# A change to a kernel

A Trainium2 kernel in raw Bass. Each change is traced through the code before it is run; then its result is given, and at the end why.

## The inputs

From the reference program:

~~~python
kernel_name = 'mk_adaln_attn_ffn_d1_seqx_r8_79da38'
~~~

The reference program's inputs, by name, type and shape:

~~~text
x: float32 [8, 128, 512]
itok_Bx16_0_63: int32 [8, 16]
itok_B_207_1644: int32 [8]
itok_B_1_14: int32 [8]
L0_cond_Wq: float32 [4096, 512]
L0_cond_Wk: float32 [1024, 512]
L0_cond_Wv: float32 [1024, 512]
L0_cond_Wo: float32 [512, 4096]
L0_cond_q_norm_w: float32 [128]
L0_cond_k_norm_w: float32 [128]
L0_cond_k_cache: float32 [64, 32, 8, 128]
L0_cond_v_cache: float32 [64, 32, 8, 128]
L0_attn_w_gate: float32 [1376, 512]
L0_attn_w_up: float32 [1376, 512]
L0_attn_w_down: float32 [512, 1376]
L0_cond2_weight: float32 [16, 512, 512]
L0_ffn_packed_w: int32 [131072]
L0_ffn_packed_b: int32 [256]
L0_ffn_scale_w: float32 []
L0_ffn_scale_b: float32 []
~~~

## The kernel

This version passes the check below. Parts that the changes do not touch are left out, as marked.

~~~python
from contextlib import ExitStack
import concourse.bass as bass
from concourse import mybir
F32 = mybir.dt.float32
F32R = mybir.dt.float32r
BF16 = mybir.dt.bfloat16
I32 = mybir.dt.int32
U32 = mybir.dt.uint32
U16 = mybir.dt.uint16
ALU = mybir.AluOpType
ACT = mybir.ActivationFunctionType
P = 128
B, S, DM = 8, 128, 512
D, HQ, HK = 128, 32, 8
REP = HQ // HK
PAGES, PSIZE, NPP = 64, 32, 16
L = NPP * PSIZE
KEYS = L + S
HALF = KEYS // 2
NK = DM // P
NC = L // P
NJ = KEYS // P
GQ = REP * D
GW = GQ + 2 * D
STEPS = HK * B
EPS = 1e-6
SOFTMAX_SCALE = float(D) ** -0.5
NEG = -1e30
FI = 1376
DROP = FI // 2
FCH = [(i * P, min(P, FI - i * P)) for i in range((FI + P - 1) // P)]
BANKS3 = [(0, 512), (512, 512), (1024, FI - 1024)]
ROUND = 1.5 * 2.0 ** 23
TWO_PI = (6.28125, 0.0019350051879882812, 3.0199157663446503e-07)
PI = 3.141592653589793
UNPACKED = 7
LINKS = 1 + (1 + 3 * 15) + 4 + (1 + 3 * 16) + 4 + 5
SINES_READY = 3 + 2 * 7
MASK_READY = SINES_READY + 1
PI_IN = 3.1415925
C_ID, C_INV, C_PART, C_LANE, C_KEY, C_ALL = 0, 128, 192, 193, 194, 194 + L
def live(s):
    return not isinstance(s, int) or 0 <= s < STEPS
def wait(eng, sem, n):
    if not isinstance(n, int) or n > 0:
        eng.wait_ge(sem, n)
def at_most(n):
    return min(n, STEPS) if isinstance(n, int) else n
def product3(pe, out, left, right, start, stop):
    pe.matmul(out, left[0], right[0], start=start, stop=False)
    pe.matmul(out, left[0], right[1], start=False, stop=False)
    return pe.matmul(out, left[1], right[0], start=False, stop=stop)
def adaln_attn_ffn(nc, xt, xn, lens, pages, ids, wqkv, wo, qw, kw, kc, vc, wg, wu, wd, wa, pw, pb, scales,
                   consts, out):
    with ExitStack() as whole:
        def semaphore(name):
            return whole.enter_context(nc.semaphore(name))
        def tensors(stack):
            return lambda name, shape, dt=F32: stack.enter_context(nc.sbuf_tensor(name, shape, dt))
        sb = tensors(whole)
# ... lines 61 to 63 left out
        const_in = semaphore("const_in")
        xt_in = semaphore("xt_in")
        w_in = semaphore("w_in")
        wo_in = semaphore("wo_in")
        k_in = [semaphore(f"k_in{n}") for n in range(2)]
        v_in = [semaphore(f"v_in{n}") for n in range(4)]
        xt_hi_done = semaphore("xt_hi_done")
        w_hi_done = semaphore("w_hi_done")
        w_lo_done = semaphore("w_lo_done")
        wo_hi_done = semaphore("wo_hi_done")
        wo_lo_done = semaphore("wo_lo_done")
        setup_dve = semaphore("setup_dve")
        setup_pool = semaphore("setup_pool")
        sines_done = semaphore("sines_done")
        held = semaphore("held")
        idx_ready = semaphore("idx_ready")
        q_projected = semaphore("q_projected")
        kv_projected = semaphore("kv_projected")
        q_copied = semaphore("q_copied")
        kv_copied = semaphore("kv_copied")
        squares_done = semaphore("squares_done")
        eps_added = semaphore("eps_added")
        rstd_done = semaphore("rstd_done")
        rope_parts = semaphore("rope_parts")
        rope_done = semaphore("rope_done")
        kc_turned = semaphore("kc_turned")
        q_turned = semaphore("q_turned")
        kn_turned = semaphore("kn_turned")
        kc_hi_done = semaphore("kc_hi_done")
        q_hi_done = semaphore("q_hi_done")
        kn_hi_done = semaphore("kn_hi_done")
        kc_lo_done = semaphore("kc_lo_done")
        q_lo_done = semaphore("q_lo_done")
        kn_lo_done = semaphore("kn_lo_done")
        scored = [semaphore(f"scored{h}") for h in range(REP)]
        max_done = [semaphore(f"max_done{h}") for h in range(REP)]
        shift_done = [semaphore(f"shift_done{h}") for h in range(REP)]
        exp_done = [semaphore(f"exp_done{h}") for h in range(REP)]
        recip_done = semaphore("recip_done")
        probs_done = semaphore("probs_done")
        p_turned = [semaphore(f"p_turned{j}") for j in range(NJ)]
        p_copied = [semaphore(f"p_copied{j}") for j in range(NJ)]
        valued = semaphore("valued")
        o_hi_done = semaphore("o_hi_done")
        o_lo_done = semaphore("o_lo_done")
        o_projected = semaphore("o_projected")
        acc_added = semaphore("acc_added")
        with ExitStack() as phase1:
            sb = tensors(phase1)
            ps = lambda name, n: phase1.enter_context(nc.psum_tensor(name, [P, n], F32))
            proj_ps = ps("proj_ps", 512)
            turn_ps = [ps("turn_ps0", 512), ps("turn_ps1", 512)]
            score_ps = [ps("score_ps0", 1024), ps("score_ps1", 1024)]
            value_ps = ps("value_ps", 512)
# ... lines 118 to 122 left out
            wo_raw = sb("wo_raw", [P, REP, DM])
# ... lines 124 to 128 left out
            ka = sb("ka", [P, B, D])
            kb = sb("kb", [P, B, D])
            kg = sb("kg", [P, 2, NC, D])
            vt = sb("vt", [P, 4, NJ, D])
            qk = sb("qk", [P, REP + 1, D])
            rot = sb("rot", [P, REP + 1, D])
            rot_b = sb("rot_b", [P, REP + 1, D])
            kt_hi = sb("kt_hi", [P, KEYS], F32R)
            kt_lo = sb("kt_lo", [P, KEYS], F32R)
            qt_hi = sb("qt_hi", [P, GQ], F32R)
            qt_lo = sb("qt_lo", [P, GQ], F32R)
            probs = sb("probs", [P, 2, REP, KEYS])
            pt = sb("pt", [P, NJ, GQ])
            ot_hi = sb("ot_hi", [P, GQ], F32R)
            ot_lo = sb("ot_lo", [P, GQ], F32R)
            ss = sb("ss", [P, REP + 1])
# ... lines 145 to 147 left out
            rstd = sb("rstd", [P, 2, REP + 1])
            row_max = sb("row_max", [P, REP])
            shift = sb("shift", [P, REP])
# ... lines 151 to 153 left out
            pages_i = sb("pages_i", [P, B * NC], I32)
            idx = sb("idx", [P, B * NC], U32)
            x_raw = probs[:, :, :, :].rearrange("p a h k -> p (a h k)")[:, 0:B * NK * S]
            angle, turns, sines, cosines = (pt[:, i, :].rearrange("p (b f) -> p b f", b=B) for i in range(4))
            squared = sb("squared", [P, REP + 1, D])
            pos = sb("pos", [P, B])
            lens_f = sb("lens_f", [P, B])
            qkw = rot_b[:, 0:2, :]
            key_no = rot[:, 0:NC, :].rearrange("p c d -> p (c d)")
            with nc.Block() as block:
                @block.sync
                def _(sp):
# ... lines 166 to 170 left out
                    sp.dma_start(qkw[:, 1, :], kw).then_inc(const_in, 16)
                    sp.dma_start(x_raw, xt).then_inc(xt_in, 16)
                    sp.dma_start(w_raw[:, :, :], wqkv[0]).then_inc(w_in, 16)
                    sp.dma_start(wo_raw[:, :, :], wo[0]).then_inc(wo_in, 16)
                    with sp.Fori(1, HK) as g:
                        sp.wait_ge(w_hi_done, g)
                        sp.wait_ge(w_lo_done, g)
# ... lines 178 to 184 left out
                def _(pool):
# ... lines 186 to 188 left out
                    pool.tensor_scalar(idx[:, :], pages_i[:, :], float(PSIZE * HK), cst[:, C_LANE:C_LANE + 1],
                                       ALU.mult, ALU.add).then_inc(idx_ready, 1)
                    def hold(waits):
                        for sem, n in waits:
                            wait(pool, sem, n)
                        pool.sem_inc(held, 1)
                    def gather(s, b, g):
                        if b == 0 and not (isinstance(g, int) and g == 0):
                            waits = [(place, s // 2 * (NC * 16)) for place in k_in]
                            waits += [(place, s // 4 * (NC * 16)) for place in v_in]
                            hold(waits)
                            pool.tensor_scalar(idx[:, :], idx[:, :], 1.0, None, ALU.add).then_inc(idx_ready, 1)
                        hold([(idx_ready, g + 1), (kc_turned, s - 1)])
                        for c in range(NC):
                            pool.indirect_dma_start(
                                kg[:, b % 2, c, :], None, kc,
                                bass.IndirectOffsetOnAxis(ap=idx[:, b * NC + c:b * NC + c + 1], axis=0))\
                                .then_inc(k_in[b % 2], 16)
                        for c in range(NC):
                            pool.indirect_dma_start(
                                vt[:, b % 4, c, :], None, vc,
                                bass.IndirectOffsetOnAxis(ap=idx[:, b * NC + c:b * NC + c + 1], axis=0))\
                                .then_inc(v_in[b % 4], 16)
                    def norms(s, b):
                        wait(pool, squares_done, s + 1)
                        pool.tensor_tensor(ss_eps[:, :], ss[:, :], eps[:, :], ALU.add).then_inc(eps_added, 1)
                        wait(pool, eps_added, s + 1)
                        wait(pool, exp_done[REP - 1], s - 1)
                        pool.tensor_tensor(rstd[:, b % 2, :], ss_eps[:, :], power[:, :], ALU.pow)\
                            .then_inc(rstd_done, 1)
                    def step(s, b, g):
                        ahead, b3 = s + 3, (b + 3) % B
                        if live(ahead):
                            gather(ahead, b3, g + (b + 3) // B)
                            norms(ahead, b3)
                    pool.wait_ge(setup_pool, 2)
                    for s in range(-3, 0):
                        step(s, s % B, -1)
# ... lines 227 to 233 left out
                def _(pe):
                    def pair(hi, lo, at):
                        return hi[at], lo[at]
                    def project_q(s, b, g):
                        if b == 0:
                            wait(pe, w_hi_done, g + 1)
                            wait(pe, w_lo_done, g + 1)
                        wait(pe, kv_copied, s)
                        wait(pe, acc_added, s - 2)
                        for k in range(NK):
                            last = product3(pe, proj_ps[:, :], (xt_hi[:, b, k, :], xt_lo[:, b, k, :]),
                                            (w_hi[:, k, 0:GQ], w_lo[:, k, 0:GQ]), k == 0, k == NK - 1)
                        last.then_inc(q_projected, 1)
                    def project_kv(s, b):
                        wait(pe, q_copied, s + 1)
                        for k in range(NK):
                            last = product3(pe, proj_ps[:, 0:2 * D], (xt_hi[:, b, k, :], xt_lo[:, b, k, :]),
                                            (w_hi[:, k, GQ:GW], w_lo[:, k, GQ:GW]), k == 0, k == NK - 1)
                        last.then_inc(kv_projected, 1)
                    def turn_cached_k(s, b):
                        wait(pe, p_copied[3], s - 1)
                        wait(pe, k_in[b % 2], (s // 2 + 1) * (NC * 16))
                        for c in range(NC):
                            last = pe.transpose(turn_ps[0][:, c * P:(c + 1) * P], kg[:, b % 2, c, :], ident)
                        last.then_inc(kc_turned, 1)
                    def turn_q(s):
                        wait(pe, p_copied[4], s - 1)
                        wait(pe, rope_done, s + 1)
                        for h in range(REP):
                            last = pe.transpose(turn_ps[1][:, h * P:(h + 1) * P], rot[:, h, :], ident)
                        last.then_inc(q_turned, 1)
                    def turn_new_k(s):
                        wait(pe, kc_lo_done, s + 1)
                        pe.transpose(turn_ps[0][:, 0:P], rot[:, REP, :], ident).then_inc(kn_turned, 1)
                    def scores(s):
                        wait(pe, q_lo_done, s + 1)
                        wait(pe, kn_lo_done, s + 1)
                        for h in range(REP):
                            wait(pe, max_done[(h + 2) % REP], s if h < 2 else s + 1)
                            for a in range(2):
                                last = product3(pe, score_ps[h % 2][:, 512 * a:512 * a + HALF],
                                                (qt_hi[:, h * P:(h + 1) * P], qt_lo[:, h * P:(h + 1) * P]),
                                                (kt_hi[:, a * HALF:(a + 1) * HALF], kt_lo[:, a * HALF:(a + 1) * HALF]),
                                                True, True)
                            last.then_inc(scored[h], 1)
                    def turn_probs(s, b, j):
                        if j == 0:
                            wait(pe, probs_done, s + 1)
                            wait(pe, q_lo_done, at_most(s + 2))
                        elif j == 1:
                            wait(pe, kn_lo_done, at_most(s + 2))
                        else:
                            wait(pe, p_copied[j - 2], s + 1)
                        for h in range(REP):
                            last = pe.transpose(turn_ps[1 - j % 2][:, h * P:(h + 1) * P],
                                                probs[:, b % 2, h, j * P:(j + 1) * P], ident)
                        last.then_inc(p_turned[j], 1)
                    def values(s, b, j):
                        if j == 0:
                            wait(pe, v_in[b % 4], (s // 4 + 1) * (NC * 16))
                            wait(pe, kv_copied, s + 1)
                        wait(pe, p_copied[j], s + 1)
                        last = pe.matmul(value_ps[:, :], vt[:, b % 4, j, :], pt[:, j, :],
                                         start=(j == 0), stop=(j == NJ - 1))
                        if j == NJ - 1:
                            last.then_inc(valued, 1)
                    def project_o(s, b, g):
                        if b == 0:
                            wait(pe, wo_hi_done, g + 1)
                            wait(pe, wo_lo_done, g + 1)
                        wait(pe, kv_copied, at_most(s + 4))
                        wait(pe, o_lo_done, s + 1)
                        for h in range(REP):
                            at = slice(h * P, (h + 1) * P)
                            last = product3(pe, proj_ps[:, :], (ot_hi[:, at], ot_lo[:, at]),
                                            (wo_hi[:, h, :], wo_lo[:, h, :]), h == 0, h == REP - 1)
                        last.then_inc(o_projected, 1)
                    def step(s, b, g):
                        b2, b3 = (b + 2) % B, (b + 3) % B
                        if live(s):
                            turn_probs(s, b, 0)
                            turn_probs(s, b, 1)
                        if live(s + 3):
                            project_q(s + 3, b3, g + (b + 3) // B)
                        if live(s):
                            for j in range(NJ):
                                values(s, b, j)
                                if j + 2 < NJ:
                                    turn_probs(s, b, j + 2)
                        if live(s + 2):
                            turn_cached_k(s + 2, b2)
                            turn_q(s + 2)
                        if live(s + 3):
                            project_kv(s + 3, b3)
                        if live(s + 2):
                            turn_new_k(s + 2)
                        if live(s):
                            project_o(s, b, g)
                        if live(s + 2):
                            scores(s + 2)
# ... lines 334 to 345 left out
                def _(act):
                    def split_w(g):
                        wait(act, w_in, (g + 1) * 16)
                        wait(act, kv_projected, g * B)
                        act.activation(w_hi[:, :, :], w_raw[:, :, :], ACT.Copy).then_inc(w_hi_done, 1)
                    def split_wo(g):
                        wait(act, wo_in, (g + 1) * 16)
                        wait(act, o_projected, g * B)
                        act.activation(wo_hi[:, :, :], wo_raw[:, :, :], ACT.Copy).then_inc(wo_hi_done, 1)
                    def copy_q(s):
                        wait(act, q_projected, s + 1)
                        wait(act, rope_done, s)
                        act.activation(qk[:, 0:REP, :].rearrange("p h d -> p (h d)"), proj_ps[:, :], ACT.Copy)\
                            .then_inc(q_copied, 1)
                    def copy_kv(s, b):
                        wait(act, kv_projected, s + 1)
                        act.activation(qk[:, REP, :], proj_ps[:, 0:D], ACT.Copy)
                        act.activation(vt[:, b % 4, NC, :], proj_ps[:, D:2 * D], ACT.Copy).then_inc(kv_copied, 1)
                    def squares(s):
                        wait(act, eps_added, s)
                        wait(act, q_copied, s + 1)
                        wait(act, kv_copied, s + 1)
                        for h in range(REP + 1):
                            last = act.activation(squared[:, h, :], qk[:, h, :], ACT.Square, accum_out=ss[:, h:h + 1])
                        last.then_inc(squares_done, 1)
                    def split_cached_k(s):
                        wait(act, kc_turned, s + 1)
                        act.activation(kt_hi[:, 0:L], turn_ps[0][:, :], ACT.Copy).then_inc(kc_hi_done, 1)
                    def split_q(s):
                        wait(act, q_turned, s + 1)
                        act.activation(qt_hi[:, :], turn_ps[1][:, :], ACT.Copy).then_inc(q_hi_done, 1)
                    def split_new_k(s):
                        wait(act, kn_turned, s + 1)
                        act.activation(kt_hi[:, L:KEYS], turn_ps[0][:, 0:P], ACT.Copy).then_inc(kn_hi_done, 1)
                    def exps(s, b):
                        wait(act, recip_done, s)
                        for h in range(REP):
                            wait(act, shift_done[h], s + 1)
                            row = probs[:, b % 2, h, :]
                            act.activation(row, row, ACT.Exp, bias=shift[:, h:h + 1],
                                           scale=rstd[:, b % 2, h:h + 1], accum_out=sums[:, h:h + 1])\
                                .then_inc(exp_done[h], 1)
                    def copy_probs(s, j):
                        wait(act, p_turned[j], s + 1)
                        act.activation(pt[:, j, :], turn_ps[1][:, :], ACT.Copy).then_inc(p_copied[j], 1)
                    def split_o(s):
                        wait(act, valued, s + 1)
                        act.activation(ot_hi[:, :], value_ps[:, :], ACT.Copy).then_inc(o_hi_done, 1)
                    def step(s, b, g):
                        b2, b3 = (b + 2) % B, (b + 3) % B
                        if live(s):
                            copy_probs(s, 0)
                        if live(s + 3):
                            copy_q(s + 3)
                        if live(s):
                            copy_probs(s, 2)
                            copy_probs(s, 4)
                        if live(s + 2):
                            split_cached_k(s + 2)
                            split_q(s + 2)
                        if live(s):
                            split_o(s)
                        if live(s + 3):
                            copy_kv(s + 3, b3)
                        if live(s + 2):
                            split_new_k(s + 2)
                        if live(s + 3):
                            squares(s + 3)
                        if live(s + 2):
                            exps(s + 2, b2)
                        if b == B - 4 and live(s + 4):
                            split_w(g + 1)
                        if b == B - 1 and live(s + 1):
                            split_wo(g + 1)
                    act.wait_ge(setup_dve, SINES_READY)
                    act.activation(sines, sines, ACT.Sin)
                    act.activation(cosines, cosines, ACT.Sin).then_inc(sines_done, 1)
# ... lines 423 to 435 left out
                def _(dve):
                    links = [0]
                    def link(instruction):
                        links[0] += 1
                        instruction.then_inc(setup_dve, 1)
                        dve.wait_ge(setup_dve, links[0])
                    def reduced(to, quarter):
                        link(dve.tensor_scalar(turns, angle, 1 / (2 * PI), 0.25 * quarter, ALU.mult, ALU.add))
                        link(dve.tensor_scalar(turns, turns, ROUND, ROUND, ALU.add, ALU.subtract))
                        link(dve.scalar_tensor_tensor(to, turns, -TWO_PI[0], angle, ALU.mult, ALU.add))
                        link(dve.scalar_tensor_tensor(to, turns, -TWO_PI[1], to, ALU.mult, ALU.add))
                        link(dve.scalar_tensor_tensor(to, turns, -TWO_PI[2], to, ALU.mult, ALU.add))
                        link(dve.tensor_scalar(to, to, 0.5 * PI * quarter, PI_IN, ALU.add, ALU.min))
                        link(dve.tensor_scalar(to, to, -PI_IN, None, ALU.max))
                    def split_w(g):
                        wait(dve, w_hi_done, g + 1)
                        dve.tensor_tensor(w_lo[:, :, :], w_raw[:, :, :], w_hi[:, :, :].bitcast(F32), ALU.subtract)\
                            .then_inc(w_lo_done, 1)
                    def split_wo(g):
                        wait(dve, wo_hi_done, g + 1)
                        dve.tensor_tensor(wo_lo[:, :, :], wo_raw[:, :, :], wo_hi[:, :, :].bitcast(F32), ALU.subtract)\
                            .then_inc(wo_lo_done, 1)
                    def over_heads(table):
                        return table.unsqueeze(1).broadcast_to((P, REP, table.shape[-1]))
                    def rotate(s, b):
                        wait(dve, kv_copied, s + 1)
                        wait(dve, q_turned, s)
                        wait(dve, kn_turned, s)
                        q, k, lo, hi = qk[:, 0:REP, :], qk[:, REP, :], slice(0, D // 2), slice(D // 2, D)
                        dve.tensor_tensor(rot[:, 0:REP, :], q, over_heads(qa[:, b, :]), ALU.mult)
                        dve.tensor_tensor(rot_b[:, 0:REP, lo], q[:, :, hi], over_heads(qb[:, b, lo]), ALU.mult)
                        dve.tensor_tensor(rot_b[:, 0:REP, hi], q[:, :, lo], over_heads(qb[:, b, hi]), ALU.mult)
                        wait(dve, rstd_done, s + 1)
                        norm = rstd[:, b % 2, REP:REP + 1]
                        dve.scalar_tensor_tensor(rot[:, REP, :], k, norm, ka[:, b, :], ALU.mult, ALU.mult)
                        dve.scalar_tensor_tensor(rot_b[:, REP, lo], k[:, hi], norm, kb[:, b, lo], ALU.mult, ALU.mult)
                        dve.scalar_tensor_tensor(rot_b[:, REP, hi], k[:, lo], norm, kb[:, b, hi], ALU.mult, ALU.mult)\
                            .then_inc(rope_parts, 1)
                        wait(dve, rope_parts, s + 1)
                        dve.tensor_tensor(rot[:, :, :], rot[:, :, :], rot_b[:, :, :], ALU.add).then_inc(rope_done, 1)
                    def split_cached_k(s):
                        wait(dve, kc_hi_done, s + 1)
                        dve.tensor_tensor(kt_lo[:, 0:L], turn_ps[0][:, :], kt_hi[:, 0:L].bitcast(F32), ALU.subtract)\
                            .then_inc(kc_lo_done, 1)
                    def split_q(s):
                        wait(dve, q_hi_done, s + 1)
                        dve.tensor_tensor(qt_lo[:, :], turn_ps[1][:, :], qt_hi[:, :].bitcast(F32), ALU.subtract)\
                            .then_inc(q_lo_done, 1)
                    def split_new_k(s):
                        wait(dve, kn_hi_done, s + 1)
                        dve.tensor_tensor(kt_lo[:, L:KEYS], turn_ps[0][:, 0:P], kt_hi[:, L:KEYS].bitcast(F32),
                                          ALU.subtract).then_inc(kn_lo_done, 1)
                    def maxima(s, b):
                        for h in range(REP):
                            dve.wait_ge(setup_dve, MASK_READY)
                            if h == 0:
                                wait(dve, p_turned[NJ - 1], s - 1)
                            wait(dve, scored[h], s + 1)
                            dve.tensor_tensor_reduce(
                                probs[:, b % 2, h, :].rearrange("p (a k) -> p a k", a=2),
                                score_ps[h % 2][:, :].rearrange("p (a k) -> p a k", a=2)[:, :, 0:HALF],
                                mask[:, b, :].rearrange("p (a k) -> p a k", a=2),
                                1.0, -3e38, ALU.add, ALU.max, row_max[:, h:h + 1]).then_inc(max_done[h], 1)
                            wait(dve, max_done[h], s + 1)
                            dve.scalar_tensor_tensor(shift[:, h:h + 1], row_max[:, h:h + 1], -1.0,
                                                     rstd[:, b % 2, h:h + 1], ALU.mult, ALU.mult)\
                                .then_inc(shift_done[h], 1)
                    def normalise(s, b):
                        wait(dve, exp_done[REP - 1], s + 1)
                        dve.reciprocal(recips[:, :], sums[:, :]).then_inc(recip_done, 1)
                        wait(dve, recip_done, s + 1)
                        for h in range(REP):
                            row = probs[:, b % 2, h, :]
                            last = dve.tensor_scalar(row, row, recips[:, h:h + 1], None, ALU.mult)
                        last.then_inc(probs_done, 1)
                    def copy_probs(s, j):
                        wait(dve, p_turned[j], s + 1)
                        dve.tensor_copy(pt[:, j, :], turn_ps[0][:, :]).then_inc(p_copied[j], 1)
                    def split_o(s):
                        wait(dve, o_hi_done, s + 1)
                        dve.tensor_tensor(ot_lo[:, :], value_ps[:, :], ot_hi[:, :].bitcast(F32), ALU.subtract)\
                            .then_inc(o_lo_done, 1)
                    def add_up(s, b):
                        wait(dve, o_projected, s + 1)
                        dve.tensor_tensor(acc[:, b, :], acc[:, b, :], proj_ps[:, :], ALU.add).then_inc(acc_added, 1)
                    def step(s, b, g):
                        b1, b2 = (b + 1) % B, (b + 2) % B
                        if live(s):
                            copy_probs(s, 1)
                        if live(s + 2):
                            rotate(s + 2, b2)
                        if live(s):
                            copy_probs(s, 3)
                        if live(s + 1):
                            normalise(s + 1, b1)
                        if live(s + 2):
                            split_cached_k(s + 2)
                            split_q(s + 2)
                        if live(s):
                            split_o(s)
                        if live(s + 2):
                            split_new_k(s + 2)
                        if live(s):
                            add_up(s, b)
                        if live(s + 2):
                            maxima(s + 2, b2)
                        if b == B - 4 and live(s + 4):
                            split_w(g + 1)
                        if b == B - 1 and live(s + 1):
                            split_wo(g + 1)
# ... lines 546 to 582 left out
        small_in = semaphore("small_in")
        w2_in = [semaphore(f"w2_in{n}") for n in range(2)]
        wd_in = semaphore("wd_in")
        wa_in = semaphore("wa_in")
        xn_in = semaphore("xn_in")
        out_done = semaphore("out_done")
        w2_hi_done = semaphore("w2_hi_done")
        w2_lo_done = semaphore("w2_lo_done")
        unpacked = semaphore("unpacked")
        c_copied = semaphore("c_copied")
        c_turned = semaphore("c_turned")
        ct_copied = semaphore("ct_copied")
        ct_hi_done = semaphore("ct_hi_done")
        ct_lo_done = semaphore("ct_lo_done")
        gated = semaphore("gated")
        upped = semaphore("upped")
        silu_done = semaphore("silu_done")
        abs_done = semaphore("abs_done")
        search = semaphore("search")
        h_done = semaphore("h_done")
        h_turned = [semaphore(f"h_turned{n}") for n in range(3)]
        h_copied = [semaphore(f"h_copied{n}") for n in range(3)]
        downed = semaphore("downed")
        down_copied = semaphore("down_copied")
        x1_done = semaphore("x1_done")
        x1_turned = semaphore("x1_turned")
        x1_copied = semaphore("x1_copied")
        adapted = semaphore("adapted")
        y_copied = semaphore("y_copied")
        y_turned = semaphore("y_turned")
        yt_copied = semaphore("yt_copied")
        yt_hi_done = semaphore("yt_hi_done")
        yt_lo_done = semaphore("yt_lo_done")
        int4_done = semaphore("int4_done")
        int4_scaled = semaphore("int4_scaled")
        x1b_done = semaphore("x1b_done")
        res_done = semaphore("res_done")
        with ExitStack() as phase2:
            sb = tensors(phase2)
            ps = lambda name, n: phase2.enter_context(nc.psum_tensor(name, [P, n], F32))
            gate_ps, up_ps = ps("gate_ps", 1536), ps("up_ps", 1536)
            turn2_ps, out_ps = ps("turn2_ps", 512), ps("out_ps", 512)
            NF = len(FCH)
# ... lines 626 to 630 left out
            bias = sb("bias", [P, DM])
# ... lines 632 to 649 left out
            HT_JOBS = [FCH[0:4], FCH[4:8], FCH[8:]]
# ... lines 651 to 800 left out
                    def front(i):
                        wait(pool, ct_hi_done, i + 1)
                        pool.tensor_tensor(ct_lo[:, :], ct[:, :], ct_hi[:, :].bitcast(F32), ALU.subtract)\
                            .then_inc(ct_lo_done, 1)
# ... lines 805 to 827 left out
                    def link(instruction):
                        links[0] += 1
                        instruction.then_inc(unpacked, 1)
                        dve.wait_ge(unpacked, links[0])
                    def threshold(i, n):
                        return i * LINKS + n
                    def drop_lower_half(i):
                        n = [0]
                        def chain(instruction):
                            n[0] += 1
                            instruction.then_inc(search, 1)
                            dve.wait_ge(search, threshold(i, n[0]))
                        def descend(keys, bits, below, result):
                            chain(dve.memset(tried[:, :], 2.0 ** (bits - 1)))
                            for bit in range(bits - 1, -1, -1):
                                chain(dve.tensor_scalar(junk[:, :], keys, tried[:, :], None, ALU.is_lt, ALU.add,
                                                        accum_out=count[:, :]))
                                chain(dve.tensor_scalar(taken[:, :], count[:, :], below, 2.0 ** bit,
                                                        ALU.is_lt, ALU.mult))
                                chain(dve.scalar_tensor_tensor(tried[:, :] if bit else result, taken[:, :],
                                                               -(2.0 ** (bit - 1)) if bit else -1.0, tried[:, :],
                                                               ALU.add, ALU.add))
# ... lines 850 to 898 left out
_INS = ["xt", "xn", "lens", "pages", "ids", "wqkv", "wo", "qw", "kw", "kc", "vc", "wg", "wu", "wd", "wa", "pw", "pb",
        "scales", "consts"]
def kernel(x, itok_Bx16_0_63, itok_B_207_1644, itok_B_1_14, L0_cond_Wq, L0_cond_Wk, L0_cond_Wv, L0_cond_Wo,
# ... lines 902 to 927 left out
        vc=np.asarray(L0_cond_v_cache).reshape(-1, D),
# ... lines 929 to 939 left out
    args = [nc.dram_tensor(n, a.shape, mybir.dt.from_np(a.dtype), kind="ExternalInput").ap() for n, a in arrays.items()]
    out = nc.dram_tensor("out", (B * S, DM), F32, kind="ExternalOutput").ap()
# ... lines 942 to 945 left out
~~~

## The check

Each version is built for the chip and then run in the instruction-level simulator with its race detector on. The run must end, and the outputs must be finite and agree with the reference within bounds. A version can fail by a data race, a semaphore race, a deadlock, NaN or inf, wrong values, a read of memory that it has not written, or a refusal by the build. The simulator fills memory that was never written with NaN and refuses most reads of bytes that still belong to an earlier tile.

## Change 1, to the kernel above

~~~diff
--- before.py
+++ after.py
@@ -37,6 +37,7 @@
 LINKS = 1 + (1 + 3 * 15) + 4 + (1 + 3 * 16) + 4 + 5
 SINES_READY = 3 + 2 * 7
 MASK_READY = SINES_READY + 1
+TABLES_READY = MASK_READY + 1
 PI_IN = 3.1415925
 C_ID, C_INV, C_PART, C_LANE, C_KEY, C_ALL = 0, 128, 192, 193, 194, 194 + L
 def live(s):
@@ -66,7 +67,7 @@
         w_in = semaphore("w_in")
         wo_in = semaphore("wo_in")
         k_in = [semaphore(f"k_in{n}") for n in range(2)]
-        v_in = [semaphore(f"v_in{n}") for n in range(4)]
+        v_in = [semaphore(f"v_in{n}") for n in range(2)]
         xt_hi_done = semaphore("xt_hi_done")
         w_hi_done = semaphore("w_hi_done")
         w_lo_done = semaphore("w_lo_done")
@@ -102,7 +103,10 @@
         recip_done = semaphore("recip_done")
         probs_done = semaphore("probs_done")
         p_turned = [semaphore(f"p_turned{j}") for j in range(NJ)]
-        p_copied = [semaphore(f"p_copied{j}") for j in range(NJ)]
+        p_hi_done = [semaphore(f"p_hi_done{j}") for j in range(NJ)]
+        p_lo_done = [semaphore(f"p_lo_done{j}") for j in range(NJ)]
+        v_hi_done = semaphore("v_hi_done")
+        v_lo_done = semaphore("v_lo_done")
         valued = semaphore("valued")
         o_hi_done = semaphore("o_hi_done")
         o_lo_done = semaphore("o_lo_done")
@@ -129,7 +133,10 @@
             ka = sb("ka", [P, B, D])
             kb = sb("kb", [P, B, D])
             kg = sb("kg", [P, 2, NC, D])
-            vt = sb("vt", [P, 4, NJ, D])
+            vg = sb("vg", [P, 2, NC, D])
+            vn = sb("vn", [P, 4, D])
+            v_hi = sb("v_hi", [P, 2, NJ, D], F32R)
+            v_lo = sb("v_lo", [P, 2, NJ, D], F32R)
             qk = sb("qk", [P, REP + 1, D])
             rot = sb("rot", [P, REP + 1, D])
             rot_b = sb("rot_b", [P, REP + 1, D])
@@ -138,7 +145,8 @@
             qt_hi = sb("qt_hi", [P, GQ], F32R)
             qt_lo = sb("qt_lo", [P, GQ], F32R)
             probs = sb("probs", [P, 2, REP, KEYS])
-            pt = sb("pt", [P, NJ, GQ])
+            pt_hi = sb("pt_hi", [P, 2, GQ], F32R)
+            pt_lo = sb("pt_lo", [P, 2, GQ], F32R)
             ot_hi = sb("ot_hi", [P, GQ], F32R)
             ot_lo = sb("ot_lo", [P, GQ], F32R)
             ss = sb("ss", [P, REP + 1])
@@ -154,8 +162,8 @@
             pages_i = sb("pages_i", [P, B * NC], I32)
             idx = sb("idx", [P, B * NC], U32)
             x_raw = probs[:, :, :, :].rearrange("p a h k -> p (a h k)")[:, 0:B * NK * S]
-            angle, turns, sines, cosines = (pt[:, i, :].rearrange("p (b f) -> p b f", b=B) for i in range(4))
-            squared = sb("squared", [P, REP + 1, D])
+            angle, turns, sines, cosines = (wo_raw[:, i, :].rearrange("p (b f) -> p b f", b=B) for i in range(4))
+            squared = sb("squared", [P, REP + 1, D], BF16)
             pos = sb("pos", [P, B])
             lens_f = sb("lens_f", [P, B])
             qkw = rot_b[:, 0:2, :]
@@ -171,6 +179,7 @@
                     sp.dma_start(qkw[:, 1, :], kw).then_inc(const_in, 16)
                     sp.dma_start(x_raw, xt).then_inc(xt_in, 16)
                     sp.dma_start(w_raw[:, :, :], wqkv[0]).then_inc(w_in, 16)
+                    sp.wait_ge(setup_dve, TABLES_READY)
                     sp.dma_start(wo_raw[:, :, :], wo[0]).then_inc(wo_in, 16)
                     with sp.Fori(1, HK) as g:
                         sp.wait_ge(w_hi_done, g)
@@ -192,11 +201,9 @@
                         for sem, n in waits:
                             wait(pool, sem, n)
                         pool.sem_inc(held, 1)
-                    def gather(s, b, g):
+                    def gather_k(s, b, g):
                         if b == 0 and not (isinstance(g, int) and g == 0):
-                            waits = [(place, s // 2 * (NC * 16)) for place in k_in]
-                            waits += [(place, s // 4 * (NC * 16)) for place in v_in]
-                            hold(waits)
+                            hold([(place, s // 2 * (NC * 16)) for place in k_in + v_in])
                             pool.tensor_scalar(idx[:, :], idx[:, :], 1.0, None, ALU.add).then_inc(idx_ready, 1)
                         hold([(idx_ready, g + 1), (kc_turned, s - 1)])
                         for c in range(NC):
@@ -204,11 +211,19 @@
                                 kg[:, b % 2, c, :], None, kc,
                                 bass.IndirectOffsetOnAxis(ap=idx[:, b * NC + c:b * NC + c + 1], axis=0))\
                                 .then_inc(k_in[b % 2], 16)
+                    def gather_v(s, b):
+                        hold([(v_lo_done, s - 1)])
                         for c in range(NC):
                             pool.indirect_dma_start(
-                                vt[:, b % 4, c, :], None, vc,
+                                vg[:, b % 2, c, :], None, vc,
                                 bass.IndirectOffsetOnAxis(ap=idx[:, b * NC + c:b * NC + c + 1], axis=0))\
-                                .then_inc(v_in[b % 4], 16)
+                                .then_inc(v_in[b % 2], 16)
+                    def split_v(s, b):
+                        wait(pool, v_hi_done, s + 1)
+                        pool.tensor_tensor(v_lo[:, b % 2, 0:NC, :], vg[:, b % 2, :, :],
+                                           v_hi[:, b % 2, 0:NC, :].bitcast(F32), ALU.subtract)
+                        pool.tensor_tensor(v_lo[:, b % 2, NC, :], vn[:, b % 4, :],
+                                           v_hi[:, b % 2, NC, :].bitcast(F32), ALU.subtract).then_inc(v_lo_done, 1)
                     def norms(s, b):
                         wait(pool, squares_done, s + 1)
                         pool.tensor_tensor(ss_eps[:, :], ss[:, :], eps[:, :], ALU.add).then_inc(eps_added, 1)
@@ -217,10 +232,13 @@
                         pool.tensor_tensor(rstd[:, b % 2, :], ss_eps[:, :], power[:, :], ALU.pow)\
                             .then_inc(rstd_done, 1)
                     def step(s, b, g):
-                        ahead, b3 = s + 3, (b + 3) % B
-                        if live(ahead):
-                            gather(ahead, b3, g + (b + 3) // B)
-                            norms(ahead, b3)
+                        b1, b3 = (b + 1) % B, (b + 3) % B
+                        if live(s + 3):
+                            gather_k(s + 3, b3, g + (b + 3) // B)
+                            gather_v(s + 3, b3)
+                            norms(s + 3, b3)
+                        if live(s + 1):
+                            split_v(s + 1, b1)
                     pool.wait_ge(setup_pool, 2)
                     for s in range(-3, 0):
                         step(s, s % B, -1)
@@ -251,13 +269,13 @@
                                             (w_hi[:, k, GQ:GW], w_lo[:, k, GQ:GW]), k == 0, k == NK - 1)
                         last.then_inc(kv_projected, 1)
                     def turn_cached_k(s, b):
-                        wait(pe, p_copied[3], s - 1)
+                        wait(pe, p_lo_done[3], s - 1)
                         wait(pe, k_in[b % 2], (s // 2 + 1) * (NC * 16))
                         for c in range(NC):
                             last = pe.transpose(turn_ps[0][:, c * P:(c + 1) * P], kg[:, b % 2, c, :], ident)
                         last.then_inc(kc_turned, 1)
                     def turn_q(s):
-                        wait(pe, p_copied[4], s - 1)
+                        wait(pe, p_lo_done[4], s - 1)
                         wait(pe, rope_done, s + 1)
                         for h in range(REP):
                             last = pe.transpose(turn_ps[1][:, h * P:(h + 1) * P], rot[:, h, :], ident)
@@ -283,18 +301,18 @@
                         elif j == 1:
                             wait(pe, kn_lo_done, at_most(s + 2))
                         else:
-                            wait(pe, p_copied[j - 2], s + 1)
+                            wait(pe, p_lo_done[j - 2], s + 1)
                         for h in range(REP):
                             last = pe.transpose(turn_ps[1 - j % 2][:, h * P:(h + 1) * P],
                                                 probs[:, b % 2, h, j * P:(j + 1) * P], ident)
                         last.then_inc(p_turned[j], 1)
                     def values(s, b, j):
                         if j == 0:
-                            wait(pe, v_in[b % 4], (s // 4 + 1) * (NC * 16))
-                            wait(pe, kv_copied, s + 1)
-                        wait(pe, p_copied[j], s + 1)
-                        last = pe.matmul(value_ps[:, :], vt[:, b % 4, j, :], pt[:, j, :],
-                                         start=(j == 0), stop=(j == NJ - 1))
+                            wait(pe, v_lo_done, s + 1)
+                        wait(pe, p_lo_done[j], s + 1)
+                        at = (b + j) % 2
+                        last = product3(pe, value_ps[:, :], (v_hi[:, b % 2, j, :], v_lo[:, b % 2, j, :]),
+                                        (pt_hi[:, at, :], pt_lo[:, at, :]), j == 0, j == NJ - 1)
                         if j == NJ - 1:
                             last.then_inc(valued, 1)
                     def project_o(s, b, g):
@@ -316,16 +334,22 @@
                         if live(s + 3):
                             project_q(s + 3, b3, g + (b + 3) // B)
                         if live(s):
-                            for j in range(NJ):
-                                values(s, b, j)
-                                if j + 2 < NJ:
-                                    turn_probs(s, b, j + 2)
+                            values(s, b, 0)
+                            turn_probs(s, b, 2)
+                            values(s, b, 1)
+                            turn_probs(s, b, 3)
+                        if live(s + 3):
+                            project_kv(s + 3, b3)
+                        if live(s):
+                            values(s, b, 2)
+                            turn_probs(s, b, 4)
+                            values(s, b, 3)
                         if live(s + 2):
                             turn_cached_k(s + 2, b2)
+                        if live(s):
+                            values(s, b, 4)
+                        if live(s + 2):
                             turn_q(s + 2)
-                        if live(s + 3):
-                            project_kv(s + 3, b3)
-                        if live(s + 2):
                             turn_new_k(s + 2)
                         if live(s):
                             project_o(s, b, g)
@@ -360,7 +384,13 @@
                     def copy_kv(s, b):
                         wait(act, kv_projected, s + 1)
                         act.activation(qk[:, REP, :], proj_ps[:, 0:D], ACT.Copy)
-                        act.activation(vt[:, b % 4, NC, :], proj_ps[:, D:2 * D], ACT.Copy).then_inc(kv_copied, 1)
+                        wait(act, v_lo_done, s - 3)
+                        act.activation(vn[:, b % 4, :], proj_ps[:, D:2 * D], ACT.Copy).then_inc(kv_copied, 1)
+                    def split_v(s, b):
+                        wait(act, v_in[b % 2], (s // 2 + 1) * (NC * 16))
+                        wait(act, kv_copied, s + 1)
+                        act.activation(v_hi[:, b % 2, 0:NC, :], vg[:, b % 2, :, :], ACT.Copy)
+                        act.activation(v_hi[:, b % 2, NC, :], vn[:, b % 4, :], ACT.Copy).then_inc(v_hi_done, 1)
                     def squares(s):
                         wait(act, eps_added, s)
                         wait(act, q_copied, s + 1)
@@ -385,32 +415,38 @@
                             act.activation(row, row, ACT.Exp, bias=shift[:, h:h + 1],
                                            scale=rstd[:, b % 2, h:h + 1], accum_out=sums[:, h:h + 1])\
                                 .then_inc(exp_done[h], 1)
-                    def copy_probs(s, j):
+                    def split_probs(s, b, j):
                         wait(act, p_turned[j], s + 1)
-                        act.activation(pt[:, j, :], turn_ps[1][:, :], ACT.Copy).then_inc(p_copied[j], 1)
+                        act.activation(pt_hi[:, (b + j) % 2, :], turn_ps[1 - j % 2][:, :], ACT.Copy)\
+                            .then_inc(p_hi_done[j], 1)
                     def split_o(s):
                         wait(act, valued, s + 1)
                         act.activation(ot_hi[:, :], value_ps[:, :], ACT.Copy).then_inc(o_hi_done, 1)
                     def step(s, b, g):
                         b2, b3 = (b + 2) % B, (b + 3) % B
                         if live(s):
-                            copy_probs(s, 0)
+                            split_probs(s, b, 0)
+                            split_probs(s, b, 1)
                         if live(s + 3):
                             copy_q(s + 3)
                         if live(s):
-                            copy_probs(s, 2)
-                            copy_probs(s, 4)
+                            split_probs(s, b, 2)
+                            split_probs(s, b, 3)
+                        if live(s + 3):
+                            copy_kv(s + 3, b3)
+                        if live(s):
+                            split_probs(s, b, 4)
                         if live(s + 2):
                             split_cached_k(s + 2)
                             split_q(s + 2)
                         if live(s):
                             split_o(s)
-                        if live(s + 3):
-                            copy_kv(s + 3, b3)
                         if live(s + 2):
                             split_new_k(s + 2)
                         if live(s + 3):
                             squares(s + 3)
+                        if live(s + 1):
+                            split_v(s + 1, (b + 1) % B)
                         if live(s + 2):
                             exps(s + 2, b2)
                         if b == B - 4 and live(s + 4):
@@ -486,6 +522,11 @@
                         dve.tensor_tensor(kt_lo[:, L:KEYS], turn_ps[0][:, 0:P], kt_hi[:, L:KEYS].bitcast(F32),
                                           ALU.subtract).then_inc(kn_lo_done, 1)
                     def maxima(s, b):
+                        def bias(h):
+                            wait(dve, max_done[h], s + 1)
+                            dve.scalar_tensor_tensor(shift[:, h:h + 1], row_max[:, h:h + 1], -1.0,
+                                                     rstd[:, b % 2, h:h + 1], ALU.mult, ALU.mult)\
+                                .then_inc(shift_done[h], 1)
                         for h in range(REP):
                             dve.wait_ge(setup_dve, MASK_READY)
                             if h == 0:
@@ -496,10 +537,9 @@
                                 score_ps[h % 2][:, :].rearrange("p (a k) -> p a k", a=2)[:, :, 0:HALF],
                                 mask[:, b, :].rearrange("p (a k) -> p a k", a=2),
                                 1.0, -3e38, ALU.add, ALU.max, row_max[:, h:h + 1]).then_inc(max_done[h], 1)
-                            wait(dve, max_done[h], s + 1)
-                            dve.scalar_tensor_tensor(shift[:, h:h + 1], row_max[:, h:h + 1], -1.0,
-                                                     rstd[:, b % 2, h:h + 1], ALU.mult, ALU.mult)\
-                                .then_inc(shift_done[h], 1)
+                            if h:
+                                bias(h - 1)
+                        bias(REP - 1)
                     def normalise(s, b):
                         wait(dve, exp_done[REP - 1], s + 1)
                         dve.reciprocal(recips[:, :], sums[:, :]).then_inc(recip_done, 1)
@@ -508,9 +548,11 @@
                             row = probs[:, b % 2, h, :]
                             last = dve.tensor_scalar(row, row, recips[:, h:h + 1], None, ALU.mult)
                         last.then_inc(probs_done, 1)
-                    def copy_probs(s, j):
-                        wait(dve, p_turned[j], s + 1)
-                        dve.tensor_copy(pt[:, j, :], turn_ps[0][:, :]).then_inc(p_copied[j], 1)
+                    def split_probs(s, b, j):
+                        wait(dve, p_hi_done[j], s + 1)
+                        at = (b + j) % 2
+                        dve.tensor_tensor(pt_lo[:, at, :], turn_ps[1 - j % 2][:, :], pt_hi[:, at, :].bitcast(F32),
+                                          ALU.subtract).then_inc(p_lo_done[j], 1)
                     def split_o(s):
                         wait(dve, o_hi_done, s + 1)
                         dve.tensor_tensor(ot_lo[:, :], value_ps[:, :], ot_hi[:, :].bitcast(F32), ALU.subtract)\
@@ -521,11 +563,14 @@
                     def step(s, b, g):
                         b1, b2 = (b + 1) % B, (b + 2) % B
                         if live(s):
-                            copy_probs(s, 1)
+                            split_probs(s, b, 0)
+                            split_probs(s, b, 1)
                         if live(s + 2):
                             rotate(s + 2, b2)
                         if live(s):
-                            copy_probs(s, 3)
+                            split_probs(s, b, 2)
+                            split_probs(s, b, 3)
+                            split_probs(s, b, 4)
                         if live(s + 1):
                             normalise(s + 1, b1)
                         if live(s + 2):
~~~

### Trace

1. The diff, in order.
- Constant `TABLES_READY = MASK_READY + 1`, that is 19.
- `v_in` shrinks from four semaphores to two.
- `p_copied` becomes `p_hi_done` and `p_lo_done`. `v_hi_done` and `v_lo_done` are new.
- `vt` gives way to `vg` (2 slots), `vn` (4), `v_hi` and `v_lo` (2 each, F32R).
- `pt` gives way to `pt_hi` and `pt_lo`, two slots each.
- `angle`, `turns`, `sines`, `cosines` move from `pt` to `wo_raw`, and `squared` becomes BF16.
- SP waits on `setup_dve` before the first `wo_raw` load.
- Pool: `gather` becomes `gather_k` and `gather_v`; `split_v` is added, last in `step`.
- PE: waits renamed, `values` uses `product3`, `project_kv` moves earlier, `turn_cached_k` goes before `values(s, b, 4)`.
- ACT: `copy_kv` writes `vn`; `split_v` and `split_probs` are added; order changes.
- DVE: `bias(h)` lags one head; `split_probs` handles all five j.

2. Space. Removed bytes per partition: `vt` 4·5·128·4 = 10240, `pt` 5·512·4 = 10240, and 1280 from `squared`. Added: `vg` 4096, `vn` 2048, `v_hi` 5120, `v_lo` 5120, `pt_hi` 4096, `pt_lo` 4096, which is 24576. Net growth is 24576 − 21760 = 2816 bytes. Several allocations are left out, so the total cannot be formed.

3. Tables in `wo_raw`. Each of the four views needs 512 floats, and `wo_raw[:, i, :]` has DM = 512 with REP = 4 rows, so the shapes fit. Could the weight load overwrite a table still in use? SP now has `sp.wait_ge(setup_dve, TABLES_READY)` ahead of that load. The link that raises the count to 19, and any readers of the tables on another engine, are in left-out lines; nothing is concluded from them.

4. `pt` slots. At `b = 0` the slots for j = 0..4 are 0, 1, 0, 1, 0; at `b = 1` they are 1, 0, 1, 0, 1. Does ACT's write for j = 2 meet the matmul of j = 0 still reading slot 0? ACT waits `p_turned[2]`, and PE issues `turn_probs(s, b, 2)` after `values(s, b, 0)`. The TensorE page of the Trainium skill says that matmuls start and complete in program order, and it describes a transpose as a matmul, so the increment follows the read. Across steps, `split_probs(s+1, b1, 0)` takes the slot of j = 3, last read by `values(s, b, 3)`, which also precedes `turn_probs(s+1, b1, 0)`. Closed.

5. Turn banks. `turn_probs(s, b, 2)` overwrites `turn_ps[1]` after `wait(pe, p_lo_done[j - 2], s + 1)`, and DVE's subtraction is the last reader. `turn_cached_k(s + 2)` waits `p_lo_done[3] >= s + 1`, which frees `turn_ps[0]`; `turn_q(s + 2)` waits `p_lo_done[4]` in the same way. Between ACT and DVE, `split_probs` on DVE waits `p_hi_done[j]`. No bank is shared without an order.

6. `v_hi` and `vn` reuse. ACT's `split_v(s + 1)` writes the slot that `values(s - 1)` read. Earlier in the same ACT step, `split_o(s)` waits `valued >= s + 1`, so those reads are over. Pool's earlier read of `v_hi` is covered too, because `values(s - 1)` waited `v_lo_done`. `vn[:, b % 4, :]` is rewritten after `wait(act, v_lo_done, s - 3)`, which means index s − 4 has been consumed. Both are sound if the counts are reached.

7. `gather_v`, counts. It fills `vg[:, b % 2]`, whose previous contents belong to s − 2. `hold([(v_lo_done, s - 1)])` asks for s − 1 increments, meaning `split_v` for 0..s−2. The count is right for the slot. Who supplies it, and where does that stand in program order?

8. The only increment is Pool's own: `v_hi[:, b % 2, NC, :].bitcast(F32), ALU.subtract).then_inc(v_lo_done, 1)` in `split_v`. The name `v_lo_done` is new in this diff, so no unchanged line can increment it. `hold` runs `wait(pool, sem, n)`, so the wait is on Pool's queue as well.

9. Pool's `step` runs `gather_k(s + 3, ...)`, `gather_v(s + 3, b3)`, `norms(s + 3, b3)`, then `split_v(s + 1, b1)`. The three prologue trips of `for s in range(-3, 0)`:
- s = −3: `gather_v(0, 0)` asks for −1, and `wait` skips it. `split_v(-2)` is not live.
- s = −2: `gather_v(1, 1)` asks for 0, skipped. `split_v(-1)` is not live.
- s = −1: `gather_v(2, 2)` asks for `v_lo_done >= 1`, an integer above 0, so a real `wait_ge` is emitted. `split_v(0, 0)`, which would make it 1, is the last call of this very trip.

Pool therefore waits for an instruction behind its own wait.

10. Could Pool slip past the wait? The PSUM page of the Trainium skill describes the GpSimdE queue as strict FIFO, and `hold` places a `wait_ge` in that program. Gathers, `norms` and `split_v` after it cannot be reached first. ACT doing `split_v(0)` raises only `v_hi_done`, so it does not help.

11. General trip, were the prologue passed: at s = 4, `gather_v(7)` asks for 6 increments, while the `split_v` calls of trips −1..3 give indices 0..4, which is 5. The sixth, `split_v(5)`, follows in the same trip. The shortage is one on every trip, and the last gather at s + 3 = 63 has it too.

12. What starves next: `norms(2)` never runs, so `rstd_done` stays at 2, and DVE's `rotate(2)` in step 0 stops at `wait(dve, rstd_done, s + 1)` with 3. PE's `values(0, 0, 0)` waits `v_lo_done >= 1` and stops too. The stall spreads to all the compute engines.

13. Remaining places. `bias(h - 1)` waits its own `max_done` before reading `row_max`, and `bias(REP - 1)` finishes the set; `exps` waits each `shift_done[h]`. `project_kv(s + 3)` placed earlier needs `q_copied`, and ACT's `copy_q(s + 3)` needs only `split_probs` 0 and 1 ahead of it, so there is no PE–ACT cycle. The idx bump in `gather_k` waits for `k_in + v_in` at `s // 2 * (NC * 16)`, which is 4 × 64 = 256 each at s = 8, matching four completed uses per slot.

14. Weighing. Slot rotation, bank order and ACT reuse close on printed waits. Space and the table timing rest partly on unseen lines and show no printed fault. The Pool self-wait at s = −1 holds on every schedule and comes before the first output exists. The forecast is a deadlock, with Pool held at `v_lo_done >= 1` in front of `split_v(0)`.

Verdict before the run: it deadlocks (chance of passing: 2 in 100).

### Result

The version deadlocked.

~~~text
DeadlockException: Deadlock detected!
simulate(): machine quiescent with 27 timeline(s) still parked — deadlock:
  core 0 I-168: parked on SemWait { wait: SyncWait { sync_type: semaphore, id: 170, ant_name: Some("v_lo_done"), wait_mode: sem_ge_imm, wait_value: Some(1), wait_reg: None }, receive_overhead_ns: 8 }
  core 0 I-3018: parked on SemWait { wait: SyncWait { sync_type: semaphore, id: 126, ant_name: Some("rope_done"), wait_mode: sem_ge_reg, wait_value: None, wait_reg: Some("Activation_tmp_3015") }, receive_overhead_ns: 8 }
  core 0 I-3919: parked on SemWait { wait: SyncWait { sync_type: semaphore, id: 124, ant_name: Some("rstd_done"), wait_mode: sem_ge_reg, wait_value: None, wait_reg: Some("DVE_tmp_3908") }, receive_overhead_ns: 7 }
[cut]
~~~

## Trying a fix

Steps 8 and 9 found it: I-168, parked on `v_lo_done` with wait_value 1, is the hold of `gather_v(2, 2)`. The `rstd_done` and `rope_done` lines follow, as in step 12; the message is cut. `split_v` must precede `gather_v` within the trip.

~~~diff
--- before.py
+++ after.py
@@ -236,8 +236,9 @@
                         if live(s + 3):
                             gather_k(s + 3, b3, g + (b + 3) // B)
-                            gather_v(s + 3, b3)
                             norms(s + 3, b3)
                         if live(s + 1):
                             split_v(s + 1, b1)
+                        if live(s + 3):
+                            gather_v(s + 3, b3)
                     pool.wait_ge(setup_pool, 2)
                     for s in range(-3, 0):
~~~

`split_v(s + 1)` then supplies increment s + 2 before `gather_v(s + 3)` asks for it. Its own wait ends after ACT's `split_v(s + 1)`, which needs V from two Pool trips earlier and `norms(s + 2)` from the previous one, so no cycle returns. The slot guard and `idx` order stay, and no space is added. The left-out Pool loop and a second, hidden fault are the remaining risks; a pass is likely. Chance of passing: 88 in 100.

The patched version passed the check.

The patched version passed (not run on a chip). The patch cures the fault: the order in which `split_v(s + 1)` precedes `gather_v(s + 3)` is the one the slot needs, and the whole change stays. V gathers give up being issued ahead of `norms`. By the printed waits, moving `split_v` ahead of `gather_k` would also do. "as in step 12" fits `rstd_done`; that step does not name `rope_done`.

## Why change 1 failed

A strict FIFO queue cannot pass a wait that only its own later instruction meets; the rule rests on the queue order cited in step 10. Before, four `vt` slots needed no Pool count: `kc_turned >= s - 1` implied, by PE's order, that `values(s - 4)` had run. A chip would hang as well (not run): the Trainium skill's page on debugging hangs lists unsatisfiable semaphore waits as a cause.

The trace in hindsight. The forecast was right. Step 9 decided it, with step 8 showing that Pool alone increments `v_lo_done`. The recount of step 11 holds: 6 asked, 5 supplied at s = 4.

Step 13 is false in "needs only `split_probs` 0 and 1 ahead of it": `copy_q` also has `wait(act, q_projected, s + 1)` and `wait(act, rope_done, s)`, so `copy_q(3)` needs `rope_done` at 3. The message likely shows Activation parked there. That wait depends on `rotate(2)`, so the claim missed a link of the stall.

Step 12 puts PE at `values(0, 0, 0)`; the cut message does not show PE. Step 3 is false in placing "any readers of the tables on another engine" in left-out lines: `act.activation(sines, sines, ACT.Sin)` and the same line for `cosines` are printed in ACT's block. Steps 2 and 3 left space and table timing open over left-out lines. The failing run reached simulation, so space fitted, and the patched version passed with the `TABLES_READY` wait in place.

To carry over. When a change makes an engine both wait on a semaphore and be its only incrementer, count, for the first trip with a positive threshold and for a general trip, whether the increments already stand earlier in that engine's own program order.
